# A change to a kernel

A Trainium2 kernel in raw Bass. Each change is traced through the code before it is run; then its result is given, and at the end why.

## The inputs

From the reference program:

~~~python
kernel_name = 'mk_xattn_ffn_d1_seqx_r2_6e580a'
~~~

The reference program's inputs, by name, type and shape:

~~~text
x: float32 [4, 2048, 512]
ctx_1024: float32 [4, 154, 512]
L0_xattn_Wq: float32 [512, 512]
L0_xattn_bq: float32 [512]
L0_xattn_Wk: float32 [512, 512]
L0_xattn_bk: float32 [512]
L0_xattn_Wv: float32 [512, 512]
L0_xattn_bv: float32 [512]
L0_xattn_Wo: float32 [512, 512]
L0_xattn_bo: float32 [512]
L0_ffn_w1: float32 [2048, 512]
L0_ffn_conv_w: float32 [2048, 1, 3]
L0_ffn_conv_b: float32 [2048]
L0_ffn_w2: float32 [512, 2048]
~~~

## The kernel

This version passes the check below. Parts that the changes do not touch are left out, as marked.

~~~python
from contextlib import ExitStack
import concourse.bass as bass
from concourse import mybir
ALU = mybir.AluOpType
ACT = mybir.ActivationFunctionType
AX = mybir.AxisListType
F32 = mybir.dt.float32
F16 = mybir.dt.float16
F8 = mybir.dt.float8e4
P = 128
HALF = 1536.0
ROUND = 1.5 * 2.0 ** 23
WS = 256.0
# ... lines 14 to 16 left out
def build(nc, x, ctx_in, Wq, bq, Wk, bk, Wv, bv, Wo, bo, w1, conv_w, conv_b, w2, out):
    NBATCH, L, D = x.shape
    S = ctx_in.shape[1]
    CH = w1.shape[0]
    HD = 32
    NG = D // P
    J = P // HD
    H = NG * J
    KT = D // P
    CT = CH // P
    TB = 512
    TT = TB // P
    BPB = L // TB
# ... lines 30 to 33 left out
    PAIR = 2 * S
    CG = CT // 4
    NS = NG * (J + 1)
# ... lines 37 to 42 left out
    def at(t, per, k):
        return t * per + k
    with ExitStack() as ctx:
        def sb(name, shape, dt):
            return ctx.enter_context(nc.sbuf_tensor(name, shape, dt))
        def sem(name):
            return ctx.enter_context(nc.semaphore(name))
        identf = sb("identf", [P, P], F32)
        identh = sb("identh", [P, P], F16)
        onesf = sb("onesf", [P, P], F32)
        zmain = sb("zmain", [P, NG, HD], F32)
        ztail = sb("ztail", [P, NG, P], F32)
        sel = sb("sel", [P, NG, P], F32)
        maskq = sb("maskq", [P, 2, 2, S], F16)
        maskk = sb("maskk", [P, S], F16)
        maskt = sb("maskt", [P, S], F16)
        negh = sb("negh", [P, P], F16)
        onesh = sb("onesh", [P, TB], F16)
        mhalf = sb("mhalf", [P, TT], F32)
        WqT = sb("WqT", [P, 2, KT, D], F16)
        WoT = sb("WoT", [P, 2, KT, D], F16)
        w1T = sb("w1T", [P, KT, CH], F8)
        w2T = sb("w2T", [P, CT, D], F8)
        brow = sb("brow", [2, 2, D], F16)
        bias1 = sb("bias1", [P, CT], F32)
        csum2 = sb("csum2", [1, D], F16)
# ... lines 69 to 71 left out
        kB = sb("kB", [P, NG, J * S], F16)
# ... lines 73 to 75 left out
        xr = sb("xr", [P, 4, TT, D], F32)
        xn = sb("xn", [P, TT, D], F32)
        hl = sb("hl", [P, 2, KT, TB], F16)
        qhl = sb("qhl", [P, 2, NG, TB], F16)
        qs = sb("qs", [P, H, TB], F16)
        pexp = sb("pexp", [P, 3, TB], F32)
        osb = sb("osb", [P, NG, TB], F32)
        rz = sb("rz", [P, TB], F32)
# ... lines 84 to 90 left out
        pm = sb("pm", [P, 2, TB], F32)
        r2 = sb("r2", [P, TB], F32)
        dgs = sb("dgs", [P, TT, P], F32)
        dgr = pm[:, 0, :].rearrange("p (i n) -> p i n", i=TT)
# ... lines 95 to 103 left out
        s2 = sb("s2", [P, TT], F32)
        negm = sb("negm", [P, TT, H], F16)
        negmT = sb("negmT", [H, TB], F16)
        ps = ctx.enter_context(nc.psum_tensor("ps", [P, 8, 512], F32))
        A = [ps[:, i, :] for i in range(6)]
        F = [ps[:, 6 + i, :] for i in range(2)]
        def halves(bank, n):
            return bank.bitcast(F16)[:, 0:n]
        def hq(c):
            return h[:, c, :].bitcast(F16)[:, 0:2 * TB:2]
# ... lines 114 to 152 left out
        kb_in = sem("kb_in")
# ... lines 154 to 158 left out
        xt_ok = sem("xt_ok")
        xth = sem("xth")
        xtl = sem("xtl")
        q_ok = sem("q_ok")
        qh_ok = sem("qh_ok")
        ql_ok = sem("ql_ok")
        q_in = sem("q_in")
        sq_ok = sem("sq_ok")
        mx_ok = sem("mx_ok")
        mt_ok = sem("mt_ok")
        mtc = sem("mtc")
        m_in = sem("m_in")
        s_ok = sem("s_ok")
        e_ok = sem("e_ok")
        pv_ok = sem("pv_ok")
        o_ok = sem("o_ok")
        rz_ok = sem("rz_ok")
        rb_ok = sem("rb_ok")
        at_ok = sem("at_ok")
        ah_ok = sem("ah_ok")
        al_ok = sem("al_ok")
        op_ok = sem("op_ok")
        x2_ok = sem("x2_ok")
# ... lines 182 to 197 left out
        pm_ok = sem("pm_ok")
        pmt_ok = sem("pmt_ok")
        fm = sem("fm")
        r2_ok = sem("r2_ok")
        r2c = sem("r2c")
        u_ok = sem("u_ok")
        hq_ok = sem("hq_ok")
        y_ok = sem("y_ok")
        out_ok = sem("out_ok")
# ... lines 207 to 212 stand in the diff
            with eng.Fori(0, NBATCH - 1) as b:
                for j in range(BPB):
                    slot(b * BPB + (BPB - 1 + j), (BPB - 1 + j) % BPB, None, b)
            for s in range(NB - 1, NB + 2):
                slot(s, s % BPB, s // BPB)
        def stages(s):
            if isinstance(s, int):
# ... lines 220 to 222 left out
        def _(sp):
            for i, W in enumerate((Wk, Wv, Wq, Wo)):
                sp.dma_start(wnat[:, i], W.rearrange("(i p) k -> p i k", p=P)).then_inc(w_ld[i], 16)
                if i == 0:
                    sp.dma_start(ctxm, ctx_in[:, 0:P, :].rearrange("b p d -> p b d")).then_inc(ctx_ld, 16)
                    sp.dma_start(ctxt, ctx_in[:, P:S, :].rearrange("b p d -> p b d")).then_inc(ctx_ld, 16)
            for i, b in enumerate((bq, bo, bk, bv)):
                sp.dma_start(osb[0:1, i, :], b.rearrange("(a d) -> a d", a=1)).then_inc(brow_in, 16)
# ... lines 231 to 235 left out
            sp.dma_start(brow[1:2, :, :], low[:, 0:2]).then_inc(biaslo_in, 16)
# ... lines 237 to 267 left out
            def slot(s, m, b_static, b=None):
                do_q, do_a, do_f = stages(s)
# ... lines 270 to 316 left out
        def _(pool):
# ... lines 318 to 369 left out
            def slot(s, m, b_static, b=None):
                do_q, do_a, do_f = stages(s)
# ... lines 372 to 374 left out
                def scale(c):
# ... lines 376 to 389 left out
        def _(pe):
            mm, tp = nc.tensor.matmul, nc.tensor.transpose
            pe.wait_ge(const_ok, CONSTS)
            def split_products(bank, terms, start=True, stop=True):
                n = len(terms)
                for i, (a, b_) in enumerate(terms):
                    r = mm(bank, a, b_, start=start and i == 0, stop=stop and i == n - 1)
                return r
# ... lines 398 to 425 left out
            for k in range(NG):
                for half in range(2):
# ... lines 428 to 430 left out
                    terms = [(WkT[:, a, i, k * P:(k + 1) * P], ctxT[:, c, i, cols])
# ... lines 432 to 435 left out
            for b_ in range(NBATCH):
                for lo_, hi_ in ((0, P), (P, S)):
# ... lines 438 to 442 left out
                    terms = [(ctxT[:, c, i, cols], WvT[:, a, i, :])
# ... lines 444 to 453 left out
            def w_turn(w):
                pe.wait_ge(w_step, 9 * w + 8)
                for c in range(CT):
                    if w or c >= 2:
                        pe.wait_ge(w_out, w * CT + c - 1)
                    bank = halves(F[c % 2], 512)
# ... lines 460 to 472 left out
            def slot(s, m, b_static, b=None):
                do_q, do_a, do_f = stages(s)
# ... lines 475 to 478 left out
                def score(i):
                    gi, j = divmod(i, J + 1)
                    bank = A[i % 3]
# ... lines 482 to 504 left out
                def pv(i):
# ... lines 506 to 527 left out
                def carry(bank):
                    mm(bank[:, 0:2], negh[:], onesh[:, 0:2], start=True, stop=True)
                def mm1_halo():
                    if ffn_before:
                        pe.wait_ge(out_ok, at(s, 4, 4 - 12))
                    pe.wait_ge(edge, at(s, 5, 2 - 10))
                    carry(F[0])
                    for c in range(CT):
                        for k in range(KT):
                            r = mm(F[0][:, 2 * c:2 * c + 2], w1T[:, k, c * P:(c + 1) * P], xe[:, k, :],
                                   start=k == 0, stop=k == KT - 1)
                    r.then_inc(halo_ok, 1)
                def mm1(c):
                    if c == 1:
                        pe.wait_ge(edge, at(s, 5, 4 - 10))
                    elif c >= 2:
                        pe.wait_ge(g_ok, at(s, 2 * CT, 2 * (c - 1) - 4 * CT))
                    if c >= 1:
                        carry(F[(c + 1) % 2])
# ... lines 547 to 642 stand in the diff
                        for i in range(TT):
                            r = tp(bank[:, i * P:(i + 1) * P], hlq(i)[:, k * P:(k + 1) * P], identh[:])
                        r.then_inc(xqt_ok, 1)
                    pe.wait_ge(dgs_ok, at(s, 1, 1))
                    pe.wait_ge(xqc, at(s, KT, KT))
# ... lines 648 to 670 stand in the diff
            slot(0, 0, 0)
            pe.wait_ge(w_step, 9)
            w_sums(1)
            w_turn(1)
            pe.wait_ge(w_step, 18)
            slot(1, 1, 0)
            slot(2, 2, 0)
            with pe.Fori(0, NBATCH - 1) as b:
                for j in range(BPB):
                    slot(b * BPB + (BPB - 1 + j), (BPB - 1 + j) % BPB, None, b)
            for s in range(NB - 1, NB + 2):
                slot(s, s % BPB, s // BPB)
        @block.scalar
        def _(act):
            def copy(o, i, **kw):
                return nc.scalar.activation(o, i, ACT.Copy, **kw)
            n = 0
            for k in range(KT):
                for half in range(2):
                    act.wait_ge(su_tp, n + 1)
                    copy(ctxT[:, 0, k, half * PAIR:(half + 1) * PAIR], A[n % 2][:, 0:PAIR]).then_inc(su_hi, 1)
                    n += 1
            for WT in (WkT, WvT, WqT, WoT):
                for k in range(KT):
                    act.wait_ge(su_tp, n + 1)
                    copy(WT[:, 0, k, :], A[n % 2][:, :], scale=WS).then_inc(su_hi, 1)
# ... lines 697 to 706 left out
            for b_ in range(NBATCH):
                for part, rows in ((0, P), (1, S1)):
# ... lines 709 to 713 left out
                    copy(vsb[0:rows, 2 * part + b_ % 2, :], A[2 + n % 2][0:rows, :], scale=1.0 / WS).then_inc(su_kvh, 1)
                    n += 1
            act.wait_ge(small_in, 32)
            def slot(s, m, b_static, b=None):
                do_q, do_a, do_f = stages(s)
                def exp(i):
                    act.wait_ge(s_ok, at(s, NS, i + 1))
                    if i >= 3:
                        act.wait_ge(pv_ok, at(s, NS, i - 2))
                    nc.scalar.activation(pexp[:, i % 3, :], A[i % 3], ACT.Exp).then_inc(e_ok, 1)
                def o_copy(k):
                    act.wait_ge(pv_ok, at(s, NS, (J + 1) * (k + 1)))
                    if k == 0 and not (isinstance(s, int) and s == 0):
                        act.wait_ge(xqt_ok, at(s, KT, 0))
                    if k == 0 and isinstance(s, int) and s == 0:
                        for q in v_out:
                            act.wait_ge(q, 64)
                    copy(osb[:, k, :], A[3 + 2 * (k % 2)]).then_inc(o_ok, 1)
                def tap0(c):
                    act.wait_ge(g_ok, at(s, 2 * CT, 2 * (c + 1) - 4 * CT))
                    if c == 0:
                        if isinstance(s, int) and s == 2:
                            act.wait_ge(w_tp, 2 * CT)
                        else:
                            act.wait_ge(y_ok, at(s, TT, -2 * TT))
                    nc.scalar.activation(h[:, c, :], g[:, c % 3, 0:TB], ACT.Identity, bias=cb[:, c:c + 1],
                                         scale=cw[:, c, 0:1]).then_inc(c0_ok, 1)
# ... lines 741 to 765 stand in the diff
                        act.wait_ge(u_ok, at(s, CT, -2 * CT))
                    copy(r2[:], F[0]).then_inc(r2c, 1)
# ... lines 768 to 813 stand in the diff
            ve = nc.vector
            dve.wait_ge(const_ok, CONSTS)
            dve.wait_ge(brow_in, 64)
            bl = pm[0:1, :, :].rearrange("p a t -> p (a t)").bitcast(F16).rearrange("p (a t) -> p a t", a=4)
            ve.tensor_scalar(osb[0:1, :, :], osb[0:1, :, :], WS, None, ALU.mult).then_inc(bias_ok, 1)
            dve.wait_ge(bias_ok, 1)
            for a, row in ((0, brow), (2, kvrow)):
                r = ve.tensor_copy(row[0:1, :, :], osb[0:1, a:a + 2, :])
            r.then_inc(bias_ok, 1)
            dve.wait_ge(bias_ok, 2)
            for a, row in ((0, brow), (2, kvrow)):
                r = ve.tensor_tensor(bl[:, a:a + 2], osb[0:1, a:a + 2, :], row[0:1, :, :], ALU.subtract)
            r.then_inc(bias_ok, 1)
            n = 0
            for k in range(KT):
                for half in range(2):
                    dve.wait_ge(su_hi, n + 1)
                    o = slice(half * PAIR, (half + 1) * PAIR)
                    ve.tensor_tensor(ctxT[:, 1, k, o], A[n % 2][:, 0:PAIR], ctxT[:, 0, k, o], ALU.subtract).then_inc(su_lo, 1)
                    n += 1
            for WT in (WkT, WvT, WqT, WoT):
                for k in range(KT):
                    dve.wait_ge(su_hi, n + 1)
                    ve.scalar_tensor_tensor(out=WT[:, 1, k, :], in0=A[n % 2][:, :], scalar=WS, in1=WT[:, 0, k, :],
                                            op0=ALU.mult, op1=ALU.subtract).then_inc(su_lo, 1)
# ... lines 839 to 891 left out
            def slot(s, m, b_static, b=None):
                do_q, do_a, do_f = stages(s)
                mf = m % 2
                mt = (m + 2) % BPB
                def norm1_stats():
                    dve.wait_ge(x_in, at(s, 16, 32))
                    for i in range(TT):
                        r = ve.bn_stats(st1[:, i, :], xr[:, (m + 1) % 4, i, :])
                    r.then_inc(ln1, 1)
                    dve.wait_ge(ln1, at(s, 6, 7))
                    ve.memset(tick[:], 0.0)
                    for i in range(TT):
                        r = ve.bn_aggr(mv1[:, i, :], st1[:, i, :])
                    r.then_inc(ln1, 1)
                    dve.wait_ge(ln1, at(s, 6, 8))
                    ve.tensor_scalar(nw1[:, 0, :], mv1[:, :, 1], EPS, None, ALU.add).then_inc(ln1, 1)
                def norm1():
                    dve.wait_ge(pw1, at(s, 1, 2))
                    rsqrt(ln1, s, 6, 9, nw1)
                    if do_a:
                        dve.wait_ge(xt_ok, at(s, KT, KT))
                    else:
                        for q in k_out:
                            dve.wait_ge(q, 64)
                    for i in range(TT):
                        ve.tensor_scalar(xn[:, i, :], xr[:, (m + 1) % 4, i, :], mv1[:, i, 0:1], nw1[:, 2, i:i + 1],
                                         ALU.subtract, ALU.mult).then_inc(xn_ok, 1)
                def edges():
                    last = mt == BPB - 1
                    r_ = (m + 1) % 2
                    if last:
                        ve.memset(se[:, 1:2], 0.0).then_inc(edge, 1)
                        ve.memset(xe[:, :, 1:2], 0.0).then_inc(edge, 1)
                    else:
                        dve.wait_ge(src, at(s, 1, 0))
                        ve.tensor_copy(se[:, 1:2], srow[:, r_, 0:1]).then_inc(edge, 1)
                        ve.tensor_copy(xe[:, :, 1:2], xqT[:, r_, :, 0:1]).then_inc(edge, 1)
                def halo():
                    dve.wait_ge(halo_ok, at(s, 1, -1))
                    ve.tensor_tensor(gh[:], F[0][:, 0:2 * CT].rearrange("p (c e) -> p c e", e=2),
                                     bias1[:].unsqueeze(2).to_broadcast([P, CT, 2]), ALU.add).then_inc(edge, 1)
                    dve.wait_ge(edge, at(s, 5, 3 - 10))
                    ve.tensor_tensor(gh[:], gh[:], se[:].unsqueeze(1).to_broadcast([P, CT, 2]), ALU.mult).then_inc(edge, 1)
                    dve.wait_ge(edge, at(s, 5, 4 - 10))
                    if mt == BPB - 1:
                        ve.tensor_copy(xe[:, :, 0:1], xqT[:, mf, :, TB - 1:TB])
                        ve.memset(se[:, 0:1], 0.0).then_inc(edge, 1)
                    else:
                        ve.tensor_copy(xe[:, :, 0:1], xqT[:, mf, :, TB - 1:TB])
                        ve.tensor_copy(se[:, 0:1], srow[:, mf, TB - 1:TB]).then_inc(edge, 1)
                def dequant(c):
                    dve.wait_ge(h1_ok, at(s, CT, c + 1 - 2 * CT))
                    if c >= 3:
                        dve.wait_ge(c2_ok, at(s, CT, c - 2 - 2 * CT))
                    ve.scalar_tensor_tensor(out=g[:, c % 3, 1:TB + 1], in0=F[(c + 1) % 2], scalar=bias1[:, c:c + 1],
                                            in1=srow[:, mf, :], op0=ALU.add, op1=ALU.mult).then_inc(g_ok, 1)
                    ve.tensor_copy(g[:, c % 3, 0:TB + 2:TB + 1], gh[:, c, :]).then_inc(g_ok, 1)
                def taps(c):
                    dve.wait_ge(c0_ok, at(s, CT, c + 1 - 2 * CT))
                    ve.scalar_tensor_tensor(out=h[:, c, :], in0=g[:, c % 3, 1:TB + 1], scalar=cw[:, c, 1:2],
                                            in1=h[:, c, :], op0=ALU.mult, op1=ALU.add).then_inc(c1_ok, 1)
                    dve.wait_ge(c1_ok, at(s, CT, c + 1 - 2 * CT))
                    ve.scalar_tensor_tensor(out=h[:, c, :], in0=g[:, c % 3, 2:TB + 2], scalar=cw[:, c, 2:3],
                                            in1=h[:, c, :], op0=ALU.mult, op1=ALU.add).then_inc(c2_ok, 1)
                def absmax(k):
                    dve.wait_ge(si_ok, at(s, CT, 8 * (k + 1) - 2 * CT))
                    if k == 0 and not (isinstance(s, int) and s == 2):
                        dve.wait_ge(r2_ok, at(s, 1, -2))
                    ve.tensor_reduce(pm[:, k, :], h[:, 8 * k:8 * k + 8, :].rearrange("p c t -> p t c"), AX.X, ALU.max,
                                     apply_absolute_value=True).then_inc(pm_ok, 1)
                def scales2():
                    dve.wait_ge(pmt_ok, at(s, 1, -1))
                    ve.tensor_reduce(qm2[:, 0, :], ps[:, 6:8, :].rearrange("p b (i n) -> p (b i) n", n=2 * P),
                                     AX.X, ALU.max).then_inc(fm, 1)
                    dve.wait_ge(fm, at(s, 6, 1 - 12))
                    ve.tensor_scalar(qm2[:, 1, :], qm2[:, 0, :], EPS, None, ALU.max).then_inc(fm, 1)
                    dve.wait_ge(fm, at(s, 6, 2 - 12))
                    ve.reciprocal(qm2[:, 2, :], qm2[:, 1, :]).then_inc(fm, 1)
                    ve.tensor_scalar(s2[:], qm2[:, 1, :], mw[:, 1, 3:4], None, ALU.mult).then_inc(fm, 1)
                    dve.wait_ge(fm, at(s, 6, 4 - 12))
                    ve.tensor_scalar(qm2[:, 3, :], qm2[:, 2, :], QMAX, None, ALU.mult).then_inc(fm, 1)
                    dve.wait_ge(fm, at(s, 6, 5 - 12))
# ... lines 974 to 1017 stand in the diff
                    r.then_inc(ln2, 1)
                    dve.wait_ge(ln2, at(s, 11, 1))
                    ve.memset(tick[:], 0.0)
                    for i in range(TT):
                        r = ve.bn_aggr(mv2[:, i, :], st2[:, i, :])
# ... lines 1023 to 1034 stand in the diff
                    for i in range(TT):
                        r = ve.tensor_scalar(osb[:, i, :], xr[:, m, i, :], mv2[:, i, 0:1], nw2[:, 2, i:i + 1],
                                             ALU.subtract, ALU.mult)
                    r.then_inc(ln2, 1)
                    dve.wait_ge(ln2, at(s, 11, 7))
                    ve.tensor_reduce(qm1[:, 0, :], osb[:], AX.X, ALU.max, apply_absolute_value=True).then_inc(ln2, 1)
                    dve.wait_ge(ln2, at(s, 11, 8))
                    ve.tensor_scalar(qm1[:, 1, :], qm1[:, 0, :], EPS, None, ALU.max).then_inc(ln2, 1)
                    dve.wait_ge(ln2, at(s, 11, 9))
                    ve.reciprocal(qm1[:, 2, :], qm1[:, 1, :])
                    ve.tensor_scalar(qm1[:, 0, :], qm1[:, 1, :], mw[:, 0, 3:4], None, ALU.mult).then_inc(ln2, 1)
                    dve.wait_ge(ln2, at(s, 11, 10))
                    ve.tensor_scalar(qm1[:, 3, :], qm1[:, 2, :], QMAX, None, ALU.mult).then_inc(ln2, 1)
                    dve.wait_ge(ln2, at(s, 11, 11))
                    for i in range(TT):
                        ve.tensor_scalar(hlq(i), osb[:, i, :], qm1[:, 3, i:i + 1], HALF, ALU.mult, ALU.add).then_inc(xq_ok, 1)
                    if not (isinstance(s, int) and s == 0):
                        dve.wait_ge(sr_ok, at(s, 1, 0))
# ... lines 1053 to 1074 stand in the diff
            ternary(1)
            slot(1, 1, 0)
            slot(2, 2, 0)
            with dve.Fori(0, NBATCH - 1) as b:
                for j in range(BPB):
                    slot(b * BPB + (BPB - 1 + j), (BPB - 1 + j) % BPB, None, b)
            for s in range(NB - 1, NB + 2):
                slot(s, s % BPB, s // BPB)
_INS = ["x", "ctx_1024", "L0_xattn_Wq", "L0_xattn_bq", "L0_xattn_Wk", "L0_xattn_bk", "L0_xattn_Wv", "L0_xattn_bv",
        "L0_xattn_Wo", "L0_xattn_bo", "L0_ffn_w1", "L0_ffn_conv_w", "L0_ffn_conv_b", "L0_ffn_w2"]
def kernel(**inputs):
# ... lines 1086 to 1090 left out
    for name in _INS:
        a = np.ascontiguousarray(inputs[name])
        arrays[f"in_{name}"] = a
        args.append(nc.dram_tensor(f"in_{name}", a.shape, mybir.dt.from_np(a.dtype), kind="ExternalInput").ap())
# ... lines 1095 to 1098 left out
~~~

## The check

Each version is built for the chip and then run in the instruction-level simulator with its race detector on. The run must end, and the outputs must be finite and agree with the reference within bounds. A version can fail by a data race, a semaphore race, a deadlock, NaN or inf, wrong values, a read of memory that it has not written, or a refusal by the build. The simulator fills memory that was never written with NaN and refuses most reads of bytes that still belong to an earlier tile. The race detector takes semaphore waits and drains, with what follows from them, as order. Queue order serves between TensorE's matmuls and transposes, except in the row-tile case below; on another engine it does not order a compute instruction's write after an earlier compute instruction's read, whatever the distance. It also counts as data races, when nothing orders them, two engines on one PSUM bank and 32-partition quadrant, reads included; two matmuls from different row tiles of one tiling mode into one bank and quadrant; and two Pool instructions in which different Q7 cores both read or both write the same 16 partitions, the cores being counted from each operand's start partition. A wait on an engine's compute instruction covers its earlier compute instructions. Most reads of SBUF or PSUM bytes last written under another tensor's name are refused, padding included.

## Change 1, to the kernel above

~~~diff
--- before.py
+++ after.py
@@ -207,6 +207,10 @@
         stored = sem("stored")
         CONSTS = 17 + 3 + 2 + J + NG * (2 + J) + 1
         block = ctx.enter_context(nc.Block())
+        LASTU = 11
+        def score_tiles(c):
+            n = LASTU + 1
+            return range(NS * c // n, NS * (c + 1) // n) if c < n else range(0)
         def slots(eng, slot):
             for s in range(-1, BPB - 1):
                 slot(s, s % BPB, s // BPB)
@@ -547,96 +551,83 @@
                     for k in range(KT):
                         r = mm(F[(c + 1) % 2], w1T[:, k, c * P:(c + 1) * P], xqT[:, m % 2, k, :], start=k == 0, stop=k == KT - 1)
                     r.then_inc(h1_ok, 1)
-                if do_f:
-                    mm1_halo()
-                for G in range(4):
-                    lag = 2
-                    for i in range(G * (J + 1), (G + 1) * (J + 1)):
-                        if do_a:
-                            score(i)
-                            if i >= lag:
-                                pv(i - lag)
-                        if do_f and i % (J + 1) < CG:
-                            mm1(G * CG + i % (J + 1))
-                if do_a:
-                    for i in range(NS - 2, NS):
-                        pv(i)
-                if do_a:
-                    pe.wait_ge(rz_ok, at(s, 1, 1))
-                    pe.wait_ge(o_ok, at(s, NG, NG))
-                    for k in range(NG):
-                        if k >= 2:
-                            pe.wait_ge(at_ok, at(s, NG, k - 1))
-                        mm(A[k % 2], sel[:, k, :], rz[:], start=True, stop=True).then_inc(rb_ok, 1)
-                if do_f:
-                    pe.wait_ge(pm_ok, at(s, 2, 2 - 4))
-                    for i in range(TT):
-                        for k in range(2):
-                            r = tp(F[i // 2][:, (2 * (i % 2) + k) * P:(2 * (i % 2) + k + 1) * P], pm[:, k, i * P:(i + 1) * P], identf[:])
-                    r.then_inc(pmt_ok, 1)
-                if do_f:
-                    pe.wait_ge(fm, at(s, 6, 6 - 12))
-                    for i in range(TT):
-                        r = mm(F[0][:, i * P:(i + 1) * P], onesf[:], dgr[:, i, :], start=True, stop=True)
-                    r.then_inc(r2_ok, 1)
-                if do_a:
-                    for i in range(TT):
-                        if i == 0:
-                            pe.wait_ge(ah_ok, at(s, NG, NG))
-                            pe.wait_ge(al_ok, at(s, NG, NG))
-                        if i >= 2:
-                            pe.wait_ge(x2_ok, at(s, TT, i - 1))
-                        terms = [(hl[:, c, k, i * P:(i + 1) * P], WoT[:, a, k, :])
-                                 for k in range(KT) for a, c in ((0, 0), (0, 1), (1, 0))]
-                        terms.append((onesh[0:2, 0:P], brow[:, 1, :]))
-                        split_products(A[4 + i % 2], terms).then_inc(op_ok, 1)
-                if do_q:
+                def turn_x():
                     for k in range(KT):
                         if k == 0:
                             pe.wait_ge(xn_ok, at(s, TT, 2 * TT))
-                        else:
-                            if k >= 2:
-                                pe.wait_ge(xtl, at(s, KT, KT + k - 1))
+                            if do_a:
+                                pe.wait_ge(e_ok, at(s, NS, NS))
+                        if k >= 2:
+                            pe.wait_ge(xtl, at(s, KT, KT + k - 1))
                         for i in range(TT):
-                            r = tp(A[2 + k % 2][:, i * P:(i + 1) * P], xn[:, i, k * P:(k + 1) * P], identf[:])
+                            r = tp(A[k % 2][:, i * P:(i + 1) * P], xn[:, i, k * P:(k + 1) * P], identf[:])
                         r.then_inc(xt_ok, 1)
+                def project_q(k):
+                    if k == 0:
+                        pe.wait_ge(xth, at(s, KT, 2 * KT))
+                        pe.wait_ge(xtl, at(s, KT, 2 * KT))
+                        if do_a:
+                            pe.wait_ge(o_ok, at(s, NG, NG))
+                    if k >= 2:
+                        pe.wait_ge(ql_ok, at(s, NG, NG + k - 1))
+                    terms = [(WqT[:, a, i, k * P:(k + 1) * P], hl[:, c, i, :])
+                             for i in range(KT) for a, c in ((0, 0), (0, 1), (1, 0))]
+                    terms.append((brow[:, 0, k * P:(k + 1) * P], onesh[0:2, :]))
+                    split_products(A[2 + k % 2], terms).then_inc(q_ok, 1)
+                def spread_sums(k):
+                    if k == 0:
+                        pe.wait_ge(rz_ok, at(s, 1, 1))
+                        pe.wait_ge(o_ok, at(s, NG, NG))
+                        if do_q:
+                            pe.wait_ge(xtl, at(s, KT, 2 * KT))
+                    if k >= 2:
+                        pe.wait_ge(at_ok, at(s, NG, k - 1))
+                    mm(A[k % 2], sel[:, k, :], rz[:], start=True, stop=True).then_inc(rb_ok, 1)
+                def project_out(i):
+                    if i == 0:
+                        pe.wait_ge(ah_ok, at(s, NG, NG))
+                        pe.wait_ge(al_ok, at(s, NG, NG))
+                    if i >= 2:
+                        pe.wait_ge(x2_ok, at(s, TT, i - 1))
+                    terms = [(hl[:, c, k, i * P:(i + 1) * P], WoT[:, a, k, :])
+                             for k in range(KT) for a, c in ((0, 0), (0, 1), (1, 0))]
+                    terms.append((onesh[0:2, 0:P], brow[:, 1, :]))
+                    split_products(A[4 + i % 2], terms).then_inc(op_ok, 1)
+                def query_scores(i):
+                    mq = (m + 1) % BPB
+                    if i == 0:
+                        if m == BPB - 1:
+                            pe.wait_ge(kb_in, at(b + 1 if b is not None else b_static + 1, 64, 64))
+                        pe.wait_ge(qh_ok, at(s, NG, 2 * NG))
+                        pe.wait_ge(ql_ok, at(s, NG, 2 * NG))
+                        if do_a:
+                            pe.wait_ge(at_ok, at(s, NG, NG))
                     for k in range(NG):
-                        if k == 0:
-                            pe.wait_ge(xth, at(s, KT, 2 * KT))
-                            pe.wait_ge(xtl, at(s, KT, 2 * KT))
-                            if do_a:
-                                pe.wait_ge(x2_ok, at(s, TT, TT))
-                        if k >= 2:
-                            pe.wait_ge(ql_ok, at(s, NG, NG + k - 1))
-                        terms = [(WqT[:, a, i, k * P:(k + 1) * P], hl[:, c, i, :])
-                                 for i in range(KT) for a, c in ((0, 0), (0, 1), (1, 0))]
-                        terms.append((brow[:, 0, k * P:(k + 1) * P], onesh[0:2, :]))
-                        split_products(A[4 + k % 2], terms).then_inc(q_ok, 1)
-                    if m == BPB - 1:
-                        pe.wait_ge(kb_in, at(b + 1 if b is not None else b_static + 1, 64, 64))
-                    mq = (m + 1) % BPB
-                    n = 0
-                    for i in range(TT):
-                        for k in range(NG):
-                            if n == 0:
-                                pe.wait_ge(qh_ok, at(s, NG, 2 * NG))
-                            if n >= 2:
-                                pe.wait_ge(mx_ok, at(s, 16, 16 + n - 1))
-                            masked = mq == 0 and i < 2
-                            for half in range(2):
-                                bank = A[2 * (n % 2) + half][:, 0:PAIR]
-                                r = mm(bank, qhl[:, 0, k, i * P:(i + 1) * P], kB[:, k, half * PAIR:(half + 1) * PAIR],
-                                       start=True, stop=not masked)
-                                if masked:
-                                    r = mm(bank, identh[:], maskq[:, i].rearrange("p a s -> p (a s)"), start=False, stop=True)
-                            r.then_inc(sq_ok, 1)
-                            n += 1
-                if do_a:
+                        n = i * NG + k
+                        if n >= 2:
+                            pe.wait_ge(mx_ok, at(s, 16, 16 + n - 1))
+                        masked = mq == 0 and i < 2
+                        for half in range(2):
+                            bank = A[2 * (n % 2) + half][:, 0:PAIR]
+                            r = mm(bank, qhl[:, 0, k, i * P:(i + 1) * P], kB[:, k, half * PAIR:(half + 1) * PAIR],
+                                   start=True, stop=not masked)
+                            if masked:
+                                r = mm(bank, identh[:], maskq[:, i].rearrange("p a s -> p (a s)"), start=False, stop=True)
+                        r.then_inc(sq_ok, 1)
+                def turn_maxima():
+                    pe.wait_ge(mx_ok, at(s, 16, 32))
+                    if do_a:
+                        pe.wait_ge(x2_ok, at(s, TT, TT))
+                    bank = halves(A[4], TB)
+                    for i in range(TT):
+                        r = tp(bank[0:H, i * P:(i + 1) * P], negm[:, i, :], identh[:])
+                    r.then_inc(mt_ok, 1)
+                def turn_xq():
                     for k in range(KT):
                         if k == 0:
                             pe.wait_ge(xq_ok, at(s, TT, TT))
                             if do_q:
-                                pe.wait_ge(ql_ok, at(s, NG, 2 * NG))
+                                pe.wait_ge(mtc, at(s, 1, 2))
                         if k >= 2:
                             pe.wait_ge(xqc, at(s, KT, k - 1))
                         bank = halves(A[4 + k % 2], TB)
@@ -648,23 +639,71 @@
                     for i in range(TT):
                         r = mm(A[5][:, i * P:(i + 1) * P], onesf[:], dgs[:, i, :], start=True, stop=True)
                     r.then_inc(sr_ok, 1)
+                def turn_pm():
+                    pe.wait_ge(pm_ok, at(s, 2, 2 - 4))
+                    for i in range(TT):
+                        for k in range(2):
+                            r = tp(F[i // 2][:, (2 * (i % 2) + k) * P:(2 * (i % 2) + k + 1) * P], pm[:, k, i * P:(i + 1) * P], identf[:])
+                    r.then_inc(pmt_ok, 1)
+                def spread_scales():
+                    pe.wait_ge(fm, at(s, 6, 6 - 12))
+                    for i in range(TT):
+                        r = mm(F[0][:, i * P:(i + 1) * P], onesf[:], dgr[:, i, :], start=True, stop=True)
+                    r.then_inc(r2_ok, 1)
+                def mm2(i):
+                    if i == 0:
+                        pe.wait_ge(hq_ok, at(s, CT, -CT))
+                    if i >= 2:
+                        pe.wait_ge(out_ok, at(s, 4, i - 1 - 8))
+                    bank = F[(i + 1) % 2]
+                    mm(bank, negh[0:1, :], csum2[:], start=True, stop=False)
+                    for c in range(CT):
+                        r = mm(bank, hq(c)[:, i * P:(i + 1) * P], w2T[:, c, :], start=False, stop=c == CT - 1)
+                    r.then_inc(y_ok, 1)
+                if do_f:
+                    mm1_halo()
+                for c in range(CT):
+                    if do_a:
+                        for i in score_tiles(c):
+                            score(i)
+                            if i >= 2:
+                                pv(i - 2)
+                        if c == LASTU:
+                            for i in range(NS - 2, NS):
+                                pv(i)
+                    if do_f:
+                        mm1(c)
+                    if do_q and c == 13:
+                        turn_x()
                 if do_q:
-                    pe.wait_ge(mx_ok, at(s, 16, 32))
-                    bank = halves(A[4], TB)
-                    for i in range(TT):
-                        r = tp(bank[0:H, i * P:(i + 1) * P], negm[:, i, :], identh[:])
-                    r.then_inc(mt_ok, 1)
-                if do_f:
-                    for i in range(TT):
-                        if i == 0:
-                            pe.wait_ge(hq_ok, at(s, CT, -CT))
-                        if i >= 2:
-                            pe.wait_ge(out_ok, at(s, 4, i - 1 - 8))
-                        bank = F[(i + 1) % 2]
-                        mm(bank, negh[0:1, :], csum2[:], start=True, stop=False)
-                        for c in range(CT):
-                            r = mm(bank, hq(c)[:, i * P:(i + 1) * P], w2T[:, c, :], start=False, stop=c == CT - 1)
-                        r.then_inc(y_ok, 1)
+                    for k in range(2):
+                        project_q(k)
+                if do_f:
+                    turn_pm()
+                if do_q:
+                    for k in range(2, NG):
+                        project_q(k)
+                if do_f:
+                    spread_scales()
+                if do_a:
+                    for k in range(NG):
+                        spread_sums(k)
+                for i in range(TT):
+                    if do_a:
+                        project_out(i)
+                    if do_q:
+                        query_scores(i)
+                if do_f:
+                    mm2(0)
+                if do_q:
+                    turn_maxima()
+                if do_f:
+                    mm2(1)
+                    mm2(2)
+                if do_a:
+                    turn_xq()
+                if do_f:
+                    mm2(3)
             slot(-1, BPB - 1, -1)
             w_sums(0)
             w_turn(0)
@@ -741,25 +780,6 @@
                 def silu(c):
                     act.wait_ge(c2_ok, at(s, CT, c + 1 - 2 * CT))
                     nc.scalar.activation(h[:, c, :], h[:, c, :], ACT.Silu).then_inc(si_ok, 1)
-                for G in range(4):
-                    if do_a:
-                        for i in range(G * (J + 1), (G + 1) * (J + 1)):
-                            exp(i)
-                            if do_f and i % (J + 1) < CG:
-                                tap0(G * CG + i % (J + 1))
-                        if G >= 1:
-                            o_copy(G - 1)
-                    elif do_f:
-                        for c in range(G * CG, (G + 1) * CG):
-                            tap0(c)
-                    if do_f and G >= 1:
-                        for c in range((G - 1) * CG, G * CG):
-                            silu(c)
-                if do_a:
-                    o_copy(NG - 1)
-                if do_f:
-                    for c in range(3 * CG, 4 * CG):
-                        silu(c)
                 def r2_copy():
                     act.wait_ge(r2_ok, at(s, 1, -1))
                     if not (isinstance(s, int) and s == 2):
@@ -768,46 +788,62 @@
                 def rounded(c):
                     act.wait_ge(u_ok, at(s, CT, c + 1 - 2 * CT))
                     copy(hq(c), h[:, c, :], bias=HALF).then_inc(hq_ok, 1)
+                def x_high(k):
+                    act.wait_ge(xt_ok, at(s, KT, KT + k + 1))
+                    if k == 0 and (not isinstance(s, int) or s >= 1):
+                        act.wait_ge(op_ok, at(s, TT, 0))
+                    copy(hl[:, 0, k, :], A[k % 2]).then_inc(xth, 1)
+                def q_high(k):
+                    act.wait_ge(q_ok, at(s, NG, NG + k + 1))
+                    if k == 0 and do_a:
+                        act.wait_ge(q_in, at(s, 192, 192))
+                    copy(qhl[:, 0, k, :], A[2 + k % 2], scale=1.0 / WS).then_inc(qh_ok, 1)
+                def at_high(k):
+                    act.wait_ge(at_ok, at(s, NG, k + 1))
+                    if k == 0:
+                        act.wait_ge(q_ok, at(s, NG, 2 * NG) if do_q else at(s, NG, NG))
+                    copy(hl[:, 0, k, :], osb[:, k, :]).then_inc(ah_ok, 1)
+                for c in range(CT):
+                    if do_a:
+                        for i in score_tiles(c):
+                            exp(i)
+                            if i % (J + 1) == 3 and i > J:
+                                o_copy(i // (J + 1) - 1)
+                    if do_f:
+                        tap0(c)
+                    if do_a and c == LASTU + 1:
+                        o_copy(NG - 1)
+                    if do_f and c > LASTU:
+                        for k in range(3 * (c - LASTU - 1), 3 * (c - LASTU)):
+                            silu(k)
+                    if do_q and c >= 14:
+                        x_high(2 * (c - 14))
+                        x_high(2 * (c - 14) + 1)
+                if do_f:
+                    for k in range(3 * (CT - 1 - LASTU), CT):
+                        silu(k)
+                if do_q:
+                    for k in range(NG):
+                        q_high(k)
+                if do_f:
+                    r2_copy()
                 if do_a:
                     for k in range(NG):
-                        act.wait_ge(at_ok, at(s, NG, k + 1))
-                        if k == 0 and (not isinstance(s, int) or s >= 0):
-                            act.wait_ge(q_ok, at(s, NG, NG))
-                        copy(hl[:, 0, k, :], osb[:, k, :]).then_inc(ah_ok, 1)
-                if do_f:
-                    r2_copy()
-                if do_q:
-                    for k in range(KT):
-                        act.wait_ge(xt_ok, at(s, KT, KT + k + 1))
-                        if k == 0 and do_a:
-                            act.wait_ge(op_ok, at(s, TT, TT))
-                        copy(hl[:, 0, k, :], A[2 + k % 2]).then_inc(xth, 1)
-                if do_f:
-                    for c in range(0, 4):
+                        at_high(k)
+                if do_f:
+                    for c in range(CT):
                         rounded(c)
                 if do_q:
-                    for k in range(NG):
-                        act.wait_ge(q_ok, at(s, NG, NG + k + 1))
-                        if k == 0 and do_a:
-                            act.wait_ge(q_in, at(s, 192, 192))
-                        copy(qhl[:, 0, k, :], A[4 + k % 2], scale=1.0 / WS).then_inc(qh_ok, 1)
-                if do_f:
-                    for c in range(4, 12):
-                        rounded(c)
+                    act.wait_ge(mt_ok, at(s, 1, 2))
+                    if do_a:
+                        act.wait_ge(m_in, at(s, 16, 16))
+                    copy(negmT[:], halves(A[4], TB)[0:H, :]).then_inc(mtc, 1)
                 if do_a:
                     for k in range(KT):
                         act.wait_ge(xqt_ok, at(s, KT, k + 1))
                         copy(xqT[:, m % 2, k, :], halves(A[4 + k % 2], TB)).then_inc(xqc, 1)
                     act.wait_ge(sr_ok, at(s, 1, 1))
                     copy(srow[:, m % 2, :], A[5]).then_inc(src, 1)
-                if do_q:
-                    act.wait_ge(mt_ok, at(s, 1, 2))
-                    if do_a:
-                        act.wait_ge(m_in, at(s, 16, 16))
-                    copy(negmT[:], halves(A[4], TB)[0:H, :]).then_inc(mtc, 1)
-                if do_f:
-                    for c in range(12, 16):
-                        rounded(c)
             slots(act, slot)
         @block.vector
         def _(dve):
@@ -974,44 +1010,41 @@
                     for i in range(TT):
                         r = ve.tensor_scalar(dgr[:, i, :], identf[:], qm2[:, 3, i:i + 1], None, ALU.mult)
                     r.then_inc(fm, 1)
-                if do_f:
-                    edges()
-                    halo()
-                    for c in range(CT):
-                        dequant(c)
-                        if c >= 1:
-                            taps(c - 1)
-                        if c == 13:
-                            absmax(0)
-                    taps(CT - 1)
-                if do_q:
-                    norm1_stats()
-                    norm1()
-                if do_a:
+                def x_low(k):
+                    dve.wait_ge(xth, at(s, KT, KT + k + 1))
+                    ve.tensor_tensor(hl[:, 1, k, :], A[k % 2], hl[:, 0, k, :], ALU.subtract).then_inc(xtl, 1)
+                def q_low(k):
+                    dve.wait_ge(qh_ok, at(s, NG, NG + k + 1))
+                    ve.scalar_tensor_tensor(out=qhl[:, 1, k, :], in0=A[2 + k % 2], scalar=1.0 / WS, in1=qhl[:, 0, k, :],
+                                            op0=ALU.mult, op1=ALU.subtract).then_inc(ql_ok, 1)
+                def reciprocal():
                     dve.wait_ge(pv_ok, at(s, NS, NS))
                     if not (isinstance(s, int) and s == 0):
                         dve.wait_ge(rb_ok, at(s, NG, 0))
                     ve.reciprocal(rz[:], A[4]).then_inc(rz_ok, 1)
-                if do_f:
-                    absmax(1)
-                if do_a:
+                def attention():
+                    for k in range(NG + 1):
+                        if k < NG:
+                            dve.wait_ge(rb_ok, at(s, NG, k + 1))
+                            ve.tensor_tensor(osb[:, k, :], osb[:, k, :], A[k % 2], ALU.mult).then_inc(at_ok, 1)
+                        if k >= 1:
+                            dve.wait_ge(ah_ok, at(s, NG, k))
+                            ve.tensor_tensor(hl[:, 1, k - 1, :], osb[:, k - 1, :], hl[:, 0, k - 1, :],
+                                             ALU.subtract).then_inc(al_ok, 1)
+                def residual(i):
+                    dve.wait_ge(op_ok, at(s, TT, i + 1))
+                    ve.scalar_tensor_tensor(out=xr[:, m, i, :], in0=A[4 + i % 2], scalar=1.0 / WS, in1=xr[:, m, i, :],
+                                            op0=ALU.mult, op1=ALU.add).then_inc(x2_ok, 1)
+                def maxima(i):
                     for k in range(NG):
-                        dve.wait_ge(rb_ok, at(s, NG, k + 1))
-                        ve.tensor_tensor(osb[:, k, :], osb[:, k, :], A[k % 2], ALU.mult).then_inc(at_ok, 1)
-                        dve.wait_ge(ah_ok, at(s, NG, k + 1))
-                        ve.tensor_tensor(hl[:, 1, k, :], osb[:, k, :], hl[:, 0, k, :], ALU.subtract).then_inc(al_ok, 1)
-                if do_f:
-                    scales2()
-                if do_a:
-                    for i in range(TT):
-                        dve.wait_ge(op_ok, at(s, TT, i + 1))
-                        ve.scalar_tensor_tensor(out=xr[:, m, i, :], in0=A[4 + i % 2], scalar=1.0 / WS, in1=xr[:, m, i, :],
-                                                op0=ALU.mult, op1=ALU.add).then_inc(x2_ok, 1)
-                if do_q:
-                    for k in range(KT):
-                        dve.wait_ge(xth, at(s, KT, KT + k + 1))
-                        ve.tensor_tensor(hl[:, 1, k, :], A[2 + k % 2], hl[:, 0, k, :], ALU.subtract).then_inc(xtl, 1)
-                if do_a:
+                        n = i * NG + k
+                        dve.wait_ge(sq_ok, at(s, 16, 16 + n + 1))
+                        if n == 0 and do_a:
+                            dve.wait_ge(mt_ok, at(s, 1, 1))
+                        banks = ps[:, 2 * (n % 2):2 * (n % 2) + 2, 0:PAIR].rearrange("p b (e s) -> p b e s", s=S)
+                        ve.tensor_reduce(negm[:, i, k * J:(k + 1) * J].rearrange("p (b e) -> p b e", b=2), banks,
+                                         AX.X, ALU.max, negate=True).then_inc(mx_ok, 1)
+                def norm2():
                     dve.wait_ge(x2_ok, at(s, TT, TT))
                     for i in range(TT):
                         r = ve.bn_stats(st2[:, i, :], xr[:, m, i, :])
@@ -1023,12 +1056,7 @@
                     r.then_inc(ln2, 1)
                     dve.wait_ge(ln2, at(s, 11, 2))
                     ve.tensor_scalar(nw2[:, 0, :], mv2[:, :, 1], EPS, None, ALU.add).then_inc(ln2, 1)
-                if do_q:
-                    for k in range(NG):
-                        dve.wait_ge(qh_ok, at(s, NG, NG + k + 1))
-                        ve.scalar_tensor_tensor(out=qhl[:, 1, k, :], in0=A[4 + k % 2], scalar=1.0 / WS, in1=qhl[:, 0, k, :],
-                                                op0=ALU.mult, op1=ALU.subtract).then_inc(ql_ok, 1)
-                if do_a:
+                def quantise():
                     dve.wait_ge(pw2, at(s, 1, 1))
                     rsqrt(ln2, s, 11, 3, nw2)
                     dve.wait_ge(al_ok, at(s, NG, NG))
@@ -1053,22 +1081,60 @@
                     for i in range(TT):
                         r = ve.tensor_scalar(dgs[:, i, :], identf[:], qm1[:, 0, i:i + 1], None, ALU.mult)
                     r.then_inc(dgs_ok, 1)
+                def result(i):
+                    dve.wait_ge(y_ok, at(s, TT, i + 1 - 2 * TT))
+                    ve.scalar_tensor_tensor(out=xr[:, (m + 2) % 4, i, :], in0=F[(i + 1) % 2], scalar=s2[:, i:i + 1],
+                                            in1=xr[:, (m + 2) % 4, i, :], op0=ALU.mult, op1=ALU.add).then_inc(out_ok, 1)
+                if do_f:
+                    edges()
+                    halo()
+                for c in range(CT + 2):
+                    if do_f:
+                        if c < CT:
+                            dequant(c)
+                        if c >= 2:
+                            taps(c - 2)
+                    if do_q and c == 6:
+                        norm1_stats()
+                    if do_q and c == 8:
+                        norm1()
+                    if do_a and c == 14:
+                        reciprocal()
+                    if do_q and c == 15:
+                        x_low(0)
+                        x_low(1)
                 if do_q:
-                    n = 0
-                    for i in range(TT):
-                        for k in range(NG):
-                            dve.wait_ge(sq_ok, at(s, 16, 16 + n + 1))
-                            if n == 0 and do_a:
-                                dve.wait_ge(mt_ok, at(s, 1, 1))
-                            banks = ps[:, 2 * (n % 2):2 * (n % 2) + 2, 0:PAIR].rearrange("p b (e s) -> p b e s", s=S)
-                            ve.tensor_reduce(negm[:, i, k * J:(k + 1) * J].rearrange("p (b e) -> p b e", b=2), banks,
-                                             AX.X, ALU.max, negate=True).then_inc(mx_ok, 1)
-                            n += 1
-                if do_f:
-                    for i in range(TT):
-                        dve.wait_ge(y_ok, at(s, TT, i + 1 - 2 * TT))
-                        ve.scalar_tensor_tensor(out=xr[:, (m + 2) % 4, i, :], in0=F[(i + 1) % 2], scalar=s2[:, i:i + 1],
-                                                in1=xr[:, (m + 2) % 4, i, :], op0=ALU.mult, op1=ALU.add).then_inc(out_ok, 1)
+                    x_low(2)
+                    x_low(3)
+                if do_f:
+                    absmax(0)
+                if do_q:
+                    q_low(0)
+                if do_f:
+                    absmax(1)
+                if do_q:
+                    q_low(1)
+                if do_f:
+                    scales2()
+                if do_q:
+                    q_low(2)
+                    q_low(3)
+                if do_a:
+                    attention()
+                for i in range(TT):
+                    if do_a:
+                        residual(i)
+                    if do_q:
+                        maxima(i)
+                if do_a:
+                    norm2()
+                if do_f:
+                    result(0)
+                if do_a:
+                    quantise()
+                if do_f:
+                    for i in range(1, TT):
+                        result(i)
             slot(-1, BPB - 1, -1)
             ternary(0)
             slot(0, 0, 0)
~~~

### Trace

1. The hunks, in order.
- Hunk 1: adds `LASTU = 11` and `score_tiles(c)`, which spreads the NS score tiles over mm1 steps 0 to 11.
- Hunk 2 (PE): turns inline stages into functions. turn_x moves from A[2],A[3] to A[0],A[1]; project_q from A[4],A[5] to A[2],A[3]. With hunk 3, query_scores is interleaved with project_out, turn_maxima (A[4]) goes before turn_xq (A[4],A[5]), and mm2 is split.
- Hunk 3 (PE): the remaining functions and the new order, with `if do_q and c == 13: turn_x()` inside the mm1 loop.
- Hunks 4 and 5 (ACT): x_high reads A[k % 2] at c 14 and 15, q_high reads A[2 + k % 2], at_high waits on q_ok up to 2·NG, and mtc comes before xqc.
- Hunks 6 to 8 (DVE): functions x_low, q_low, reciprocal, attention, residual, maxima, norm2, quantise and result. taps lag by two, norm1 runs at c 6 and 8, x_low(0) and x_low(1) run at c == 15, and x_low(2) and x_low(3) after the loop.

2. Constants. J = 128/32 = 4. The `osb` and `hl` shapes with TT = 4 fit D = 512, so NG = KT = 4 and NS = 20. CT = 16 fits the old `rounded` ranges 0..4, 4..12 and 12..16. score_tiles gives 0; 1,2; 3,4; 5; and so on up to 18,19 at c = 11, covering 20 tiles once each. PE and ACT use the same function.

3. Can exp and pv starve in the new grouping? exp(i) waits s_ok for tile i and pv_ok i-2; PE runs score(i) then pv(i-2). o_copy(0) follows exp(8) and needs pv(4), issued after score(6). pv(10), the first of group 2, follows score(12), well after o_copy(0). The printed waits show no cycle here; the inner lines of score and pv are left out.

4. Banks in a slot with do_q and do_a. turn_x on A[0],A[1] waits `e_ok, at(s, NS, NS)`, so every exp has read A[0..2]. project_q on A[2],A[3] adds `o_ok, at(s, NG, NG)`, covering o_copy(2) of A[3]. spread_sums waits xtl 2·KT before taking A[0],A[1] back. query_scores waits ql_ok and at_ok before A[0..3]. project_out on A[4],A[5] follows ah_ok and al_ok, which come after the reciprocal of A[4] and all o_copies. These orders are closed by waits.

5. hl reuse. at_high(0) overwrites `hl[:, 0]` after `q_ok, at(s, NG, 2 * NG)`, so the four projections have read it. x_high(0) waits `op_ok, at(s, TT, 0)`, the previous slot's project_out. Its xt_ok wait also covers the previous slot's turn_xq, an earlier PE instruction. No open access.

6. A[4] at the tail. turn_maxima waits x2_ok TT; turn_xq then waits `mtc, at(s, 1, 2)` before writing A[4]. ACT copies negmT before xqc, the same order as PE, so those two engines agree.

7. The mm1 loop with the lagging taps. mm1(c) for c >= 2 waits g_ok 2(c-1), meaning dequant(c-2) has finished. dequant(c) waits h1_ok c+1 and c2_ok c-2, that is taps(c-3), issued at iteration c-1. For c = 3 that is taps(0), issued at c = 2. The last trips, c = 16 and 17, run taps(14) and taps(15). The chain alone progresses.

8. turn_x inside that loop: does any of its waits need a later mm1? PE order near it is mm1(13), turn_x, mm1(14), mm1(15). For k = 2 the line is `pe.wait_ge(xtl, at(s, KT, KT + k - 1))`. At s = 2 that is 2·4 + 5 = 13. Slots -1, 0 and 1 each give four xtl increments, 12 in all. The thirteenth must come from x_low(0) of slot 2 itself.

9. When does x_low(0) issue? On DVE it is under `if do_q and c == 15`, after `dequant(c)` with c = 15 in the same iteration. dequant(15) waits `h1_ok, at(s, CT, c + 1 - 2 * CT)`, which at s = 2 is 32 + 16 - 32 = 16. That sixteenth increment is mm1(15)'s, behind turn_x on PE. PE thus waits for DVE and DVE for PE.

10. Can ACT break the ring? x_low(0) also needs xth from x_high(0), placed at c == 14 after tap0(14). tap0(14) waits `g_ok` 2·15 = 30, which is dequant(14), needing mm1(14), also behind turn_x. This is a second closed ring. The only visible incrementer of xtl is x_low, so nothing else can lift it.

11. Does a slot with both do_q and do_f exist? The `s == 2` exceptions in tap0 and absmax, with `at(s, CT, -2 * CT)`, put the first FFN at slot 2. do_q serves slot s+1 and is still live at slot 2 and through the Fori body, where query work for the next batch is explicit. stages itself is left out, but its use agrees. Slots -1 to 1 have no mm1, dequant or tap0, so there k = 2 is fed: ACT reaches x_high(0) and DVE x_low(0) without any h1_ok wait.

12. Remaining places, briefly. norm1 at c == 8 waits pw1 and the previous slot's xt_ok; the Pool and SP slot orders are left out and cannot be judged. result(0) before quantise needs hq_ok of all 16 rounded tiles, which on ACT precede mtc, so the printed lines add no ring there. The new operands keep their former engines and memories: matmul output in PSUM, and one PSUM input per Vector instruction.

13. Weighing. The printed lines of slots -1 to 1 show no race or unwritten read. In slot 2, PE stops for certain in turn_x at k = 2 on xtl 13, DVE at the latest before dequant(14) on h1_ok, and ACT at the latest at tap0(14). The ring holds on every schedule. The forecast is a hang.

Verdict before the run: it deadlocks (chance of passing: 3 in 100).

### Result

The version deadlocked.

~~~text
DeadlockException: Deadlock detected!
simulate(): machine quiescent with 56 timeline(s) still parked — deadlock:
  core 0 I-184: parked on SemWait { wait: SyncWait { sync_type: semaphore, id: 136, ant_name: Some("qh_ok"), wait_mode: sem_ge_imm, wait_value: Some(16), wait_reg: None }, receive_overhead_ns: 0 }
  core 0 I-2548: parked on SemWait { wait: SyncWait { sync_type: semaphore, id: 134, ant_name: Some("xtl"), wait_mode: sem_ge_imm, wait_value: Some(13), wait_reg: None }, receive_overhead_ns: 29 }
~~~

## Trying a fix

Steps 8 to 10 found this fault: `xtl` 13 at I-2548 is `turn_x`'s k = 2 wait in slot 2, with `mm1(14)` and `mm1(15)` queued behind it. `qh_ok` 16, parked at I-184, is slot 2's last `q_high`, likely only a follower. The k = 2 and 3 turns must follow `mm1(15)`.

~~~diff
--- before.py
+++ after.py
@@ -552,6 +552,6 @@
                         r = mm(F[(c + 1) % 2], w1T[:, k, c * P:(c + 1) * P], xqT[:, m % 2, k, :], start=k == 0, stop=k == KT - 1)
                     r.then_inc(h1_ok, 1)
-                def turn_x():
-                    for k in range(KT):
+                def turn_x(ks):
+                    for k in ks:
                         if k == 0:
                             pe.wait_ge(xn_ok, at(s, TT, 2 * TT))
@@ -675,6 +675,7 @@
                         mm1(c)
                     if do_q and c == 13:
-                        turn_x()
+                        turn_x(range(2))
                 if do_q:
+                    turn_x(range(2, KT))
                     for k in range(2):
                         project_q(k)
~~~

The first two turns wait only for `xn_ok` and `e_ok`. `mm1(14)` and `mm1(15)` then release `dequant(15)`, `tap0(15)`, `x_low(0)` and `x_low(1)`, which free k = 2 and 3. Counts, banks and the order of turns stay the same. The risk is a second fault later in slot 2 or beyond: the Pool and SP orders and the inner waits of `score` and `pv` are not printed. The printed tail traces through without a ring, so passing is likelier than not. Chance of passing: 77 in 100.

The patched version passed the check.

The run confirms that the split removes the hang, with no second fault behind it; the patched version was not run on a chip. It cures the fault and gives up two of the four turns inside the mm1 loop. The cause's "must follow `mm1(15)`" is too strong: issuing `x_high` and `x_low` for k = 0 and 1 by c == 13 on ACT and DVE is another place to mend, not run. The `qh_ok` reading partly rests on left-out lines.

## Why change 1 failed

The deciding rule comes from the code's waits and in-order queues: a wait on one engine is met only if the increment it counts needs nothing queued behind that wait. Before the change the four turns came after the whole mm1 loop, so none of that slot's `h1_ok` increments stood behind them. The Trainium skill's TensorE page lets only LDWEIGHTS be pulled ahead, with matmuls in program order, so a chip would hang too (not run).

The trace in hindsight. The forecast of a hang was right. Steps 8 and 9 decided it, and step 10's second ring recounts as well. Step 11 rested on the left-out `stages`, inferring slot 2 from the `s == 2` exceptions; the threshold in the message places the stop in slot 2, and the patch, which only moves the k = 2 and 3 turns past `mm1(14)` and `mm1(15)`, bears out that `mm1` runs there. Step 12 left the Pool and SP orders open; the message does not name the engine of I-184, but the pass shows that those orders close no further ring. Step 10's ring is gone in the patched version too, because `turn_x(range(2))` needs no `xtl` wait and `mm1(14)` can follow it.

To carry over. When a producer block is moved into another loop on one engine, compare each wait inside it with the loop step at which the other engines issue the matching increment. If that increment, or anything ahead of it on its engine, needs any instruction queued behind the wait on the waiting engine, in the same loop or after it, the engines hang.
